# Graph layer with edge messages, GRU update and two normalisations

A Trainium2 kernel in raw Bass, and a series of changes to it. Each change is traced through the code, then its result is given.

The edge stage runs over 196 tiles of 128 edges: the Pool queue gathers source and destination rows of `x`, the tensor queue transposes and multiplies them as split high and low parts, the scalar and vector queues apply SiLU into `msg`, and the sync queue stores each tile to `messages`. Beside this, one-hot matmuls into `p_cum` and `p_tab` collect which edge row belongs to which node, and `make_table` turns that into `slot_row` and `slot_used`. If `n_levels` exceeds 1, a branch on the sync, Pool, vector and tensor queues accumulates further levels through `sums` in DRAM. The node stage then walks 196 pairs of 128-node blocks with four slots each: it sums and averages messages, runs the GRU gates, applies two normalisations and stores `out`. Semaphores written by hand order the five queues, and the node-stage buffers reuse the SBUF bytes of the closed `early` group.

## The inputs

The reference program's inputs, by name, type and shape:

~~~text
x: float32 [50000, 256]
src: int32 [25000]
dst: int32 [25000]
L0_gnn_W1: float32 [256, 512]
L0_gnn_b1: float32 [256]
L0_gnn_W2: float32 [256, 256]
L0_gnn_b2: float32 [256]
L0_gnn_w_ih: float32 [768, 256]
L0_gnn_w_hh: float32 [768, 256]
L0_gnn_b_ih: float32 [768]
L0_gnn_b_hh: float32 [768]
L0_gnn_gamma: float32 [256]
L0_gnn_beta: float32 [256]
~~~

## The kernel

This version passes the check below. Parts that the changes do not touch are left out, as marked.

~~~python
from contextlib import ExitStack
import numpy as np
import concourse.bass as bass
from concourse import mybir
P = 128
D = 256
KC = D // P
NODES = 50000
EDGES = 25000
BLOCKS = 392
PAIRS = BLOCKS // 2
NODES_PAD = BLOCKS * P
TILES = 196
EDGES_PAD = TILES * P
EU = 4
QU = 4
TURNS = PAIRS // QU
BROWS = 34
CNT = D
LOC = D + 2
SUMMED = D + 2
HALF = D + 4
ROW = 2 * HALF
EMPTY = float(1 << 20)
T_LOW = 8
CODE_EXP = 127 + 10 - 24
EPS_LN = 1e-5
EPS_CNT = 1e-8
C_IDENT, C_LOWER, C_UPTO, C_IOTA = 0, P, 2 * P, 3 * P
C_BLOCK = 4 * P
C_CODE = C_BLOCK + BLOCKS
C_PART = C_CODE + TILES
C_LO1 = C_PART + 1
C_LO4 = C_LO1 + 1
C_SEL = C_LO4 + 1
C_ALL = C_SEL + BROWS
def constants():
    c = np.zeros((P, C_ALL), np.float32)
    i = np.arange(P)
    c[:, C_IDENT:C_IDENT + P] = np.eye(P)
    c[:, C_LOWER:C_LOWER + P] = i[:, None] < i[None, :]
    c[:, C_UPTO:C_UPTO + P] = i[:, None] >= i[None, :]
    c[:, C_IOTA:C_IOTA + P] = i[None, :]
    c[:, C_BLOCK:C_BLOCK + BLOCKS] = np.arange(BLOCKS)[None, :]
    t = np.arange(TILES)[None, :]
    c[:, C_CODE:C_CODE + TILES] = (1024 + i[:, None] * T_LOW + t % T_LOW) * 2.0 ** (t // T_LOW - 24)
    c[:, C_PART] = i + 1
    c[:, C_LO1] = np.where(i == 1, -1, 0)
    c[:, C_LO4] = np.where((i == 1) | (i == 33), -1, 0)
    c[:, C_SEL + 32:C_SEL + BROWS] = 1
    return c
def gnn_layer(nc, x, xt, src, dst, w1t, b1, w2, b2, wiht, whht, bih, bhh, gamma, beta, consts, out):
    f32, f32r, bf16, i32 = mybir.dt.float32, mybir.dt.float32r, mybir.dt.bfloat16, mybir.dt.int32
    fp16 = mybir.dt.float16
    ACT, ALU = mybir.ActivationFunctionType, mybir.AluOpType
    ctx = ExitStack()
    with ctx:
        def sb(name, shape, dt=f32, until=ctx):
            return until.enter_context(nc.sbuf_tensor(name, shape, dt))
        def sem(name):
            return ctx.enter_context(nc.semaphore(name))
        def sems(name, n):
            return [sem(f"{name}{i}") for i in range(n)]
        messages = nc.dram_tensor("messages", [EDGES_PAD, ROW], f32, kind="Internal").ap()
        sums = nc.dram_tensor("sums", [NODES_PAD, ROW], f32, kind="Internal").ap()
        cst = sb("cst", [P, C_ALL])
        ident = cst[:, C_IDENT:C_IDENT + P]
        lower = sb("lower", [P, P], fp16)
        upto = sb("upto", [P, P], fp16)
        iota = sb("iota", [P, P], fp16)
        blocks = sb("blocks", [P, BLOCKS], fp16)
        iota1 = sb("iota1", [P, P])
        srci = sb("srci", [P, TILES], i32)
        dsti = sb("dsti", [P, TILES], i32)
        blkf = sb("blkf", [P, TILES])
        locf = sb("locf", [P, TILES])
        ranks = sb("ranks", [P, TILES])
        slot_row = sb("slot_row", [P, BLOCKS], i32)
        slot_used = sb("slot_used", [P, BLOCKS])
        wxh, wxl = sb("wxh", [P, KC, 3 * D], f32r), sb("wxl", [P, KC, 3 * D], f32r)
        wsh, wsl = sb("wsh", [P, KC, 3 * D], f32r), sb("wsl", [P, KC, 3 * D], f32r)
        bias = sb("bias", [P, 4 * D], f32r)
        ones = sb("ones", [P, P], f32r)
        gammab, betab = sb("gammab", [P, D]), sb("betab", [P, 2 * D])
        XE = 4
        src_now, dst_now = sb("src_now", [P, 2, EU], i32), sb("dst_now", [P, 2, EU], i32)
        rows_now = sb("rows_now", [P, 2 * QU], i32)
        msg = sb("msg", [P, EU, ROW], f32r)
        ohb = sb("ohb", [P, 2, BLOCKS], fp16)
        rank = sb("rank", [P, 2])
        oha = sb("oha", [P, 2, P], fp16)
        mg = sb("mg", [P, QU, 2, ROW], f32r)
        oh = sb("oh", [P, QU, 2, P], f32r)
        hasrow = sb("hasrow", [P, QU, 2, P], f32r)
        halves = sb("halves", [P, 2])
        top, levf, levi = sb("top", [P, 1]), sb("levf", [1, 1]), sb("levi", [1, 1], i32)
        levels = sb("levels", [1, 1], i32)
        early = ExitStack()
        before, total = sb("before", [P, ROW], f32r, until=early), sb("total", [P, 2, SUMMED], until=early)
        put = sb("put", [P, ROW], f32r, until=early)
        slot_bits, slot_parts = sb("slot_bits", [P, 3, BLOCKS], i32, until=early), sb("slot_parts", [P, 4, BLOCKS], until=early)
        parity, place, pairi, loci = (sb(n, [P, TILES], i32, until=early) for n in ("parity", "place", "pairi", "loci"))
        pairf, parityf = sb("pairf", [P, TILES], until=early), sb("parityf", [P, TILES], until=early)
        w1h, w1l = (sb(n, [P, 2 * KC, D], f32r, until=early) for n in ("w1h", "w1l"))
        stage = sb("stage", [P, 2 * KC, D], until=early)
        bias1, bias1h = (sb(n, [P, D], f32r, until=early) for n in ("bias1", "bias1h"))
        xsrc, xdst = (sb(n, [P, XE, D], until=early) for n in ("xsrc", "xdst"))
        eh, el = (sb(n, [P, 2, 2 * KC * P], f32r, until=early) for n in ("eh", "el"))
        sil = sb("sil", [P, 2, D], until=early)
        w2s, b2s = sb("w2s", [P, KC, D], until=early), sb("b2s", [P, KC, BROWS], until=early)
        brow = sb("brow", [1, 3 * D + 3 * D + D], until=early)
        picked = sb("picked", [P, BLOCKS], fp16, until=early)
        wih, whh = (sb(n, [P, KC, 3 * D], until=early) for n in ("wih", "whh"))
        biash = sb("biash", [BROWS, 4 * D], f32r, until=early)
        early.close()
        xs, xts = sb("xs", [P, QU, 2 * D]), sb("xts", [P, QU, 2 * D])
        xh, xl = sb("xh", [P, QU, 2 * D], f32r), sb("xl", [P, QU, 2 * D], f32r)
        mean = sb("mean", [P, 2, 2, D])
        sh, sl = sb("sh", [P, 2, 2 * D], f32r), sb("sl", [P, 2, 2 * D], f32r)
        xb = sb("xb", [P, QU, 2 * D])
        cnt_eps, rcount = sb("cnt_eps", [P, QU, 2]), sb("rcount", [P, QU, 2])
        rz = sb("rz", [P, QU, 2, 2 * D])
        rhn, npre = sb("rhn", [P, 2, 2, D]), sb("npre", [P, 2, 2 * D])
        nt, diff = sb("nt", [P, QU, 2 * D]), sb("diff", [P, QU, 2 * D])
        zd, xn = sb("zd", [P, 2, 2 * D]), sb("xn", [P, 2, 2 * D])
        st1, ag1 = sb("st1", [P, QU, 2, 6]), sb("ag1", [P, QU, 2, 2])
        st2, ag2 = sb("st2", [P, QU, 2, 6]), sb("ag2", [P, QU, 2, 2])
        ve1, ve2, rs1, rs2, nmr = (sb(n, [P, QU, 2]) for n in ("ve1", "ve2", "rs1", "rs2", "nmr"))
        tg, uu, yy = sb("tg", [P, 2, 2 * D]), sb("uu", [P, QU, 2 * D]), sb("yy", [P, QU, 2 * D])
        pairs_of_banks = [ctx.enter_context(nc.psum_tensor(f"banks{i}", [P, 2, 512], f32)) for i in range(4)]
        pe_t, pe_m = pairs_of_banks[0], pairs_of_banks[1]
        p_cum, p_tab = pairs_of_banks[2][:, 0, :], pairs_of_banks[2][:, 1, :]
        p_wc, p_bias = pairs_of_banks[0:2], pairs_of_banks[3]
        pn_t, pn_s, pn_rz, pn_n = pairs_of_banks
        ld_w1, ld_w = sem("ld_w1"), sem("ld_w")
        ld_e, ld_c = sem("ld_e"), sem("ld_c")
        cst_ready, w_split, setup_mm, setup_cp, idx_ready = (
            sem("cst_ready"), sem("w_split"), sem("setup_mm"), sem("setup_cp"), sem("idx_ready"))
        w1_hi, b1_mm, b1_hi, w_hi = sem("w1_hi"), sem("b1_mm"), sem("b1_hi"), sem("w_hi")
        has_zero, node_ready = sem("has_zero"), sem("node_ready")
        got_src, got_dst, e_stored = sems("got_src", XE), sems("got_dst", XE), sems("e_stored", EU)
        e_xt, e_hi, e_lo, e_mm, e_msg, e_loc = (sem(n) for n in ("e_xt", "e_hi", "e_lo", "e_mm", "e_msg", "e_loc"))
# ... lines 143 to 145 left out
        pool_passed, dve_passed, sp_passed = sem("pool_passed"), sem("dve_passed"), sem("sp_passed")
        t_step, tab_ready = sem("t_step"), sem("tab_ready")
        lv_top, lv_row, lv_ready = sem("lv_top"), sem("lv_row"), sem("lv_ready")
        v_zero, v_oh, v_tab, v_step, v_rows = (sem(n) for n in ("v_zero", "v_oh", "v_tab", "v_step", "v_rows"))
# ... lines 150 to 154 left out
        S = {n: sem(n) for n in names}
        def need(eng, s, value):
            if not isinstance(value, int) or value > 0:
                eng.wait_ge(s, value)
        def need_apart(eng, passed, s, value):
            need(eng, s, value)
            eng.sem_inc(passed)
        def uses(j, slots, u):
            return j // slots if isinstance(j, int) else (j - u) // slots
        def node_turns(eng, parts, first, last):
            def step(q, u):
                for part, lag in parts:
                    if not isinstance(q, int) or 0 <= q + lag < PAIRS:
                        part(q + lag, (u + lag) % QU)
            head = QU * (-(min(lag for _, lag in parts) // QU) + 1)
            tail = PAIRS - QU * -(-max(lag for _, lag in parts) // QU)
            for q in range(first, head):
                step(q, q % QU)
            with eng.Fori(head // QU, tail // QU) as g:
                for u in range(QU):
                    step(g * QU + u, u)
            for q in range(tail, PAIRS + last):
                step(q, q % QU)
        def edges_done(eng):
            eng.wait_ge(e_mm, TILES)
            eng.wait_ge(e_ml, TILES)
        block = ctx.enter_context(nc.Block())
        W_LOADS = 12
        WC_PARTS = 2 * KC + 2
        @block.sync
        def _(sp):
            loads = [(srci[:, :], src.rearrange("(p t) -> p t", p=P)),
                     (dsti[:, :], dst.rearrange("(p t) -> p t", p=P)), (cst[:, :], consts)]
            for (a, b), done in zip(loads, (ld_e, ld_e, ld_c)):
                sp.dma_start(a, b).then_inc(done, 16)
            sp.dma_start(stage[:, :, :], w1t.rearrange("(k p) n -> p k n", p=P)).then_inc(ld_w1, 16)
# ... lines 191 to 204 left out
            assert len(more) == W_LOADS
            def store_messages(t, u):
                sp.wait_ge(e_ml, t + 1)
                sp.wait_ge(e_loc, t + 1)
                sp.dma_start(messages[bass.ds(t * P, P), :], msg[:, u, :].bitcast(f32)).then_inc(e_stored[u], 16)
            for u in range(EU):
                store_messages(u, u)
            with sp.Fori(1, TILES // EU) as g:
                for u in range(EU):
                    store_messages(g * EU + u, u)
            sp.wait_ge(lv_ready, 1)
            n_levels = sp.value_load(levels[0:1, 0:1], min_val=1, max_val=TILES)
            with sp.If(n_levels > 1):
                sp.wait_ge(v_zero, 2)
                with sp.Fori(0, BLOCKS) as b:
                    sp.dma_start(sums[bass.ds(b * P, P), :], put[:, :].bitcast(f32)).then_inc(v_put, 16)
                    need_apart(sp, sp_passed, v_put, b * 16 + 16)
                with sp.Fori(0, n_levels) as lv:
                    with sp.Fori(0, BLOCKS) as b:
                        n = lv * BLOCKS + b
                        sp.dma_start(before[:, :].bitcast(f32), sums[bass.ds(b * P, P), :]).then_inc(v_prev, 16)
                        need_apart(sp, sp_passed, v_add, n + 1)
                        sp.dma_start(sums[bass.ds(b * P, P), :], put[:, :].bitcast(f32)).then_inc(v_put, 16)
                        need_apart(sp, sp_passed, v_put, n * 16 + 16 * (BLOCKS + 1))
                sp.sem_inc(v_done)
            x_pairs = x.rearrange("(r h) d -> r (h d)", h=2)
            out_pairs = out.rearrange("(r h) d -> r (h d)", h=2)
            def load_x(q, u):
                need(sp, S["n_xl"], q - QU + 1)
                sp.dma_start(xts[:, u, :], xt[bass.ds(q * P, P), :]).then_inc(got_xt[u], 16)
                need(sp, S["n_diff"], q - QU + 1)
                need(sp, S["n_xb"], q - QU + 1)
                sp.dma_start(xs[:, u, :], x_pairs[bass.ds(q * P, P), :]).then_inc(got_x[u], 16)
            def store_y(q, u):
                sp.wait_ge(S["n_y"], q + 1)
                sp.dma_start(out_pairs[bass.ds(q * P, P), :], yy[:, u, :]).then_inc(n_stored[u], 16)
            edges_done(sp)
            sp.wait_ge(tab_ready, 1)
            node_turns(sp, ((load_x, 3), (store_y, -5)), first=-3, last=5)
            for s in range(QU):
                sp.wait_ge(n_stored[s], 16 * TURNS)
        def gather(dst_tile, table, rows, done, bound=None):
            nc.gpsimd.indirect_dma_start(
                out=dst_tile, out_offset=None, in_=rows,
                in_offset=bass.IndirectOffsetOnAxis(ap=table, axis=0),
                bounds_check=bound, oob_is_err=False).then_inc(done, 16)
        @block.gpsimd
        def _(pool):
            last_row = pool.to_reg(EDGES_PAD - 1)
            nc.gpsimd.memset(msg[:, :, 0:HALF].bitcast(f32), 1.0).then_inc(cst_ready, 1)
            nc.gpsimd.memset(msg[:, :, HALF:ROW].bitcast(f32), 0.0).then_inc(cst_ready, 1)
            pool.wait_ge(ld_e, 32)
            def gather_edges(t0, turn_no, side):
                if not isinstance(turn_no, int) or turn_no >= 2:
                    for u in range(EU):
                        pool.wait_ge(got_dst[u], 16 * (turn_no - 1))
                nc.gpsimd.tensor_copy(src_now[:, side, :], srci[:, bass.ds(t0, EU)]).then_inc(idx_now, 1)
                nc.gpsimd.tensor_copy(dst_now[:, side, :], dsti[:, bass.ds(t0, EU)]).then_inc(idx_now, 1)
                pool.wait_ge(idx_now, 2 * turn_no + 2)
                for u in range(EU):
                    need_apart(pool, pool_passed, e_xt, t0 + (u - XE + 1))
                    gather(xsrc[:, u, :], src_now[:, side, u:u + 1], x, got_src[u])
                    gather(xdst[:, u, :], dst_now[:, side, u:u + 1], x, got_dst[u])
            E_TURNS = TILES // EU
            gather_edges(0, 0, 0)
            nc.gpsimd.memset(mg[:, :, :, :].bitcast(f32), 0.0).then_inc(node_ready, 1)
            nc.gpsimd.memset(halves[:, :], -0.5).then_inc(node_ready, 1)
            nc.gpsimd.memset(hasrow[:, :, :, :].bitcast(f32), 0.0).then_inc(has_zero, 1)
            nc.gpsimd.memset(bias[:, :].bitcast(f32), 0.0).then_inc(node_ready, 1)
            nc.gpsimd.memset(b2s[:, :, 2:BROWS], 0.0).then_inc(node_ready, 1)
            pool.wait_ge(has_zero, 1)
            pool.wait_ge(node_ready, 4)
            nc.gpsimd.memset(hasrow[32:BROWS, :, :, :].bitcast(f32), 1.0).then_inc(node_ready, 1)
            pool.wait_ge(node_ready, 5)
            with pool.Fori(0, E_TURNS // 2) as g:
                for side in range(2):
                    gather_edges((g * 2 + (side + 1)) * EU, g * 2 + (side + 1), (side + 1) % 2)
            edges_done(pool)
            for u in range(EU):
                pool.wait_ge(e_stored[u], 16 * (TILES // EU))
            pool.wait_ge(tab_ready, 1)
            def node_stage(summed):
                def copy_rows(q, u):
                    need(pool, S["n_oh"], q - QU + 2)
                    nc.gpsimd.tensor_copy(rows_now[:, 2 * u:2 * u + 4], slot_row[:, bass.ds(2 * q, 4)])\
                        .then_inc(idx_now, 1)
                    pool.wait_ge(idx_now, 2 * E_TURNS + 1 + (q // 2 if isinstance(q, int) else (q - u) // 2 + u // 2))
                def gather_rows(q, u):
                    if u % 2 == 0 and not summed:
                        copy_rows(q, u)
                    for h in range(2):
                        to = mg[:, u, h, :].bitcast(f32)
                        need_apart(pool, pool_passed, S["n_seg"], q - QU + 1)
                        if summed:
                            nc.gpsimd.dma_start(to, sums[bass.ds((q * 2 + h) * P, P), :])\
                                .then_inc(got_m[2 * u + h], 16)
                        else:
                            gather(to, rows_now[:, 2 * u + h:2 * u + h + 1], messages, got_m[2 * u + h], last_row)
                def x_lo(q, u):
                    pool.wait_ge(S["n_xh"], q + 1)
                    need(pool, S["n_mm"], q - QU + 1)
                    nc.gpsimd.tensor_tensor(out=xl[:, u, :], in0=xts[:, u, :], in1=xh[:, u, :].bitcast(f32),
                                            op=ALU.subtract).then_inc(S["n_xl"], 1)
                def add_beta(q, u):
                    need(pool, S["n_u"], q - QU + 1)
                    pool.wait_ge(got_x[u], 16 * (uses(q, QU, u) + 1))
                    nc.gpsimd.tensor_tensor(out=xb[:, u, :], in0=xs[:, u, :], in1=betab[:, :], op=ALU.add)\
                        .then_inc(S["n_xb"], 1)
                def subtract_n(q, u):
                    need(pool, S["n_zd"], q - QU + 1)
                    pool.wait_ge(S["n_tanh"], q + 1)
                    nc.gpsimd.tensor_tensor(out=diff[:, u, :], in0=xs[:, u, :], in1=nt[:, u, :], op=ALU.subtract)\
                        .then_inc(S["n_diff"], 1)
                def inv_std(q, u, var, ve, free, rs, done):
                    pool.wait_ge(var, q + 1)
                    need(pool, free, q - QU + 1)
                    nc.gpsimd.tensor_tensor(out=rs[:, u, :], in0=ve[:, u, :], in1=halves[:, :], op=ALU.pow)\
                        .then_inc(done, 1)
                def inv_std1(q, u):
                    inv_std(q, u, S["n_v1"], ve1, S["n_u"], rs1, S["n_r1"])
                def inv_std2(q, u):
                    inv_std(q, u, S["n_v2"], ve2, S["n_y"], rs2, S["n_r2"])
# ... lines 327 to 331 left out
            with pool.If(n_levels > 1):
                with pool.Fori(0, n_levels) as lv:
                    with pool.Fori(0, BLOCKS) as b:
                        n = lv * BLOCKS + b
                        pool.wait_ge(v_rows, lv + 1)
                        pool.wait_ge(v_sum, n + 1)
                        nc.gpsimd.tensor_copy(rows_now[:, 0:1], slot_row[:, bass.ds(b, 1)]).then_inc(v_idx, 1)
                        need_apart(pool, pool_passed, v_idx, n + 1)
                        gather(mg[:, 0, 0, :].bitcast(f32), rows_now[:, 0:1], messages, v_got, last_row)
                pool.wait_ge(v_done, 1)
                pool.wait_ge(tab_ready, 2)
                node_stage(True)
            with pool.Else():
                node_stage(False)
        @block.scalar
        def _(act):
            def edge_hi(t, u):
                act.wait_ge(e_xt, t + 1)
                need(act, e_mm, t - 1)
                nc.scalar.activation(eh[:, u % 2, :], pe_t[:, u % 2, :], ACT.Copy).then_inc(e_hi, 1)
            def edge_silu(t, u):
                act.wait_ge(e_mm, t + 1)
                need(act, e_ml, t - 1)
                nc.scalar.activation(sil[:, u % 2, :], pe_m[:, u % 2, 0:D], ACT.Silu).then_inc(e_msg, 1)
            def edge_message_hi(t, u):
                act.wait_ge(e_msg, t + 1)
                need(act, e_stored[u], 16 * uses(t, EU, u))
                nc.scalar.activation(msg[:, u, 0:D], sil[:, u % 2, :], ACT.Copy).then_inc(e_mh, 1)
# ... lines 360 to 377 left out
            def gates(q, u):
                act.wait_ge(S["n_mm0"], q + 1)
                need(act, S["n_zd"], q - QU + 1)
                nc.scalar.activation(rz[:, u, 0, :], pn_rz[:, 0, :], ACT.Sigmoid).then_inc(S["n_rz0"], 1)
                act.wait_ge(S["n_mm"], q + 1)
                nc.scalar.activation(rz[:, u, 1, :], pn_rz[:, 1, :], ACT.Sigmoid).then_inc(S["n_rz"], 1)
            def x_hi(q, u):
                act.wait_ge(got_xt[u], 16 * (uses(q, QU, u) + 1))
                need(act, S["n_mm"], q - QU + 1)
                nc.scalar.activation(xh[:, u, :], xts[:, u, :], ACT.Copy).then_inc(S["n_xh"], 1)
            def has_edges(q, u):
                act.wait_ge(S["n_seg"], q + 1)
                need(act, S["n_mm"], q - QU + 1)
                nc.scalar.activation(hasrow[0:2, u, :, :], pn_s[0:2, :, 384:384 + P], ACT.Sign)\
                    .then_inc(S["n_has"], 1)
            def mean_rows(q, u):
                act.wait_ge(S["n_rc"], q + 1)
                need(act, S["n_st"], q - 1)
                for h in range(2):
                    last = nc.scalar.activation(mean[:, u % 2, h, :], pn_s[:, h, 0:D], ACT.Copy,
                                                scale=rcount[:, u, h:h + 1])
                last.then_inc(S["n_mean"], 1)
            def s_hi(q, u):
                act.wait_ge(S["n_st"], q + 1)
                need(act, S["n_mm"], q - 1)
                nc.scalar.activation(sh[:, u % 2, :], pn_t[:, u % 2, :], ACT.Copy).then_inc(S["n_sh"], 1)
            def tanh(q, u):
                act.wait_ge(S["n_npre"], q + 1)
                need(act, S["n_xn"], q - QU + 1)
                nc.scalar.activation(nt[:, u, :], npre[:, u % 2, :], ACT.Tanh).then_inc(S["n_tanh"], 1)
            def last_norm(q, u):
                act.wait_ge(S["n_nmr"], q + 1)
                need(act, n_stored[u], 16 * uses(q, QU, u))
                for h in range(2):
                    last = nc.scalar.activation(yy[:, u, h * D:(h + 1) * D], uu[:, u, h * D:(h + 1) * D],
                                                ACT.Identity, bias=nmr[:, u, h:h + 1], scale=rs2[:, u, h:h + 1])
                last.then_inc(S["n_y"], 1)
            act.wait_ge(ld_w, 16 * W_LOADS)
            act.wait_ge(node_ready, 5)
            nc.scalar.activation(wxh[:, :, :], whh[:, :, :], ACT.Copy).then_inc(w_hi, 1)
            for k in range(KC):
# ... lines 419 to 422 left out
            for c in range(2):
                nc.scalar.activation(biash[:, c * 2 * D:(c + 1) * 2 * D], p_bias[0:BROWS, c, :], ACT.Copy)\
                    .then_inc(w_hi, 1)
            edges_done(act)
# ... lines 427 to 429 left out
        def _(dve):
            dve.wait_ge(ld_e, 32)
            dve.wait_ge(ld_c, 16)
            steps = [
                lambda: nc.vector.tensor_copy(lower[:, :], cst[:, C_LOWER:C_LOWER + P]),
                lambda: nc.vector.tensor_copy(upto[:, :], cst[:, C_UPTO:C_UPTO + P]),
                lambda: nc.vector.tensor_copy(iota[:, :], cst[:, C_IOTA:C_IOTA + P]),
                lambda: nc.vector.tensor_copy(blocks[:, :], cst[:, C_BLOCK:C_BLOCK + BLOCKS]),
                lambda: nc.vector.tensor_scalar(iota1[:, :], cst[:, C_IOTA:C_IOTA + P], 1.0, None, ALU.add),
                lambda: nc.vector.tensor_scalar(pairi[:, :], srci[:, :], 8, None, ALU.arith_shift_right),
# ... lines 440 to 454 left out
            N_IDX = len(steps) + 5
# ... lines 456 to 466 left out
            def edge_lo(t, u):
                dve.wait_ge(e_hi, t + 1)
                need(dve, e_mm, t - 1)
                nc.vector.tensor_tensor(el[:, u % 2, :], pe_t[:, u % 2, :], eh[:, u % 2, :].bitcast(f32),
                                        ALU.subtract).then_inc(e_lo, 1)
            def edge_block(t, u):
                need(dve, e_tab, t - 1)
                nc.vector.tensor_scalar(ohb[:, u % 2, :], blocks[:, :], blkf[:, bass.ds(t, 1)], None, ALU.is_equal)\
                    .then_inc(e_oh, 1)
            def edge_local(t, u):
                need(dve, e_stored[u], 16 * uses(t, EU, u))
                nc.vector.tensor_copy(msg[:, u, LOC:LOC + 1], locf[:, bass.ds(t, 1)]).then_inc(e_loc, 1)
            def edge_message_lo(t, u):
                dve.wait_ge(e_mh, t + 1)
                nc.vector.tensor_tensor(msg[:, u, HALF:HALF + D], sil[:, u % 2, :], msg[:, u, 0:D].bitcast(f32),
                                        ALU.subtract).then_inc(e_ml, 1)
            def edge_rank(t, u):
                dve.wait_ge(e_cum, t + 1)
                nc.vector.scalar_tensor_tensor(out=picked[:, :], in0=p_cum[:, 0:BLOCKS], scalar=1.0,
                                               in1=ohb[:, u % 2, :], op0=ALU.mult, op1=ALU.mult,
                                               accum_out=rank[:, u % 2:u % 2 + 1]).then_inc(e_rank, 1)
            def edge_slot(t, u):
                dve.wait_ge(e_rank, t + 1)
                need(dve, e_tab, t - 1)
                r = rank[:, u % 2:u % 2 + 1]
                nc.vector.tensor_scalar(oha[:, u % 2, :], iota[:, :], r, cst[:, bass.ds(C_CODE + t, 1)],
                                        ALU.is_equal, ALU.mult).then_inc(e_one, 1)
                nc.vector.tensor_copy(ranks[:, bass.ds(t, 1)], r).then_inc(e_one, 1)
# ... lines 495 to 513 left out
            def make_table(step, n, done):
                code = p_tab[:, 0:BLOCKS].bitcast(i32)
                high, low, place_ = (slot_bits[:, k, :] for k in range(3))
                empty, first, row, summed = (slot_parts[:, k, :] for k in range(4))
                nc.vector.tensor_scalar(slot_used[:, :], p_tab[:, 0:BLOCKS], 0.0, None, ALU.is_gt).then_inc(step, 1)
                nc.vector.tensor_scalar(empty, p_tab[:, 0:BLOCKS], 0.0, EMPTY, ALU.is_equal, ALU.mult).then_inc(step, 1)
                nc.vector.tensor_scalar(high, code, 23, None, ALU.arith_shift_right).then_inc(step, 1)
                nc.vector.tensor_scalar(low, code, 13, T_LOW - 1, ALU.arith_shift_right, ALU.bitwise_and)\
# ... lines 522 to 533 left out
            TABLE_STEPS = 8
            dve.wait_ge(e_one, 2 * TILES)
            nc.vector.reduce_max(top[:, :], ranks[:, :], axis=mybir.AxisListType.X).then_inc(lv_top, 1)
            dve.wait_ge(e_tab, TILES)
            make_table(t_step, 0, tab_ready)
            dve.wait_ge(lv_row, 1)
            nc.vector.reduce_max(levf[:, :], p_cum[0:1, 0:P], axis=mybir.AxisListType.X).then_inc(lv_top, 1)
# ... lines 541 to 552 left out
            for c in range(2):
                dve.wait_ge(w_hi, 2 + 2 * KC + c)
                nc.vector.scalar_tensor_tensor(
                    out=bias[0:BROWS, c * 2 * D:(c + 1) * 2 * D], in0=biash[:, c * 2 * D:(c + 1) * 2 * D].bitcast(f32),
                    scalar=cst[0:BROWS, C_LO4:C_LO4 + 1], in1=p_bias[0:BROWS, c, :],
                    op0=ALU.mult, op1=ALU.add).then_inc(setup_cp, 1)
            dve.wait_ge(lv_ready, 1)
            n_levels = dve.value_load(levels[0:1, 0:1], min_val=1, max_val=TILES)
            with dve.If(n_levels > 1):
                nc.vector.memset(put[:, :].bitcast(f32), 0.0).then_inc(v_zero, 1)
                dve.wait_ge(v_zero, 1)
                nc.vector.tensor_copy(put[:, LOC:LOC + 1], cst[:, C_PART:C_PART + 1]).then_inc(v_zero, 1)
                with dve.Fori(0, n_levels) as lv:
                    with dve.Fori(0, TILES) as t:
# ... lines 567 to 575 left out
                    need_apart(dve, dve_passed, v_step, (lv + 1) * (TABLE_STEPS + 1))
                    with dve.Fori(0, BLOCKS) as b:
                        n = lv * BLOCKS + b
                        dve.wait_ge(v_got, n * 16 + 16)
                        nc.vector.tensor_scalar(oh[:, 0, 0, :], iota1[:, :], mg[:, 0, 0, LOC:LOC + 1].bitcast(f32),
# ... lines 581 to 590 left out
                        dve.wait_ge(v_acc, n * 3 + 2)
                        nc.vector.tensor_copy(put[:, 0:SUMMED], total[:, 1, :]).then_inc(v_acc, 1)
                        dve.wait_ge(v_acc, n * 3 + 3)
                        nc.vector.tensor_tensor(put[:, HALF:HALF + SUMMED], total[:, 1, :],
                                                put[:, 0:SUMMED].bitcast(f32), ALU.subtract).then_inc(v_add, 1)
                nc.vector.memset(slot_used[:, :], 1.0).then_inc(tab_ready, 1)
                dve.wait_ge(tab_ready, 2)
            def one_hot(q, u):
                need(dve, S["n_seg"], q - QU + 1)
# ... lines 600 to 605 left out
            def gated_h(q, u):
                dve.wait_ge(S["n_rz"], q + 1)
                nc.vector.tensor_tensor(rhn[:, u % 2, :, :], rz[:, u, :, 0:D], pn_n[:, :, 0:D], ALU.mult)\
                    .then_inc(S["n_rhn"], 1)
            def n_input(q, u):
                dve.wait_ge(S["n_rhn"], q + 1)
                need(dve, S["n_tanh"], q - 1)
                nc.vector.tensor_tensor(npre[:, u % 2, :].rearrange("p (h d) -> p h d", h=2), rhn[:, u % 2, :, :],
                                        pn_n[:, :, D:2 * D], ALU.add).then_inc(S["n_npre"], 1)
            def s_lo(q, u):
                dve.wait_ge(S["n_sh"], q + 1)
                nc.vector.tensor_tensor(sl[:, u % 2, :], pn_t[:, u % 2, :], sh[:, u % 2, :].bitcast(f32),
                                        ALU.subtract).then_inc(S["n_sl"], 1)
            def count_eps(q, u):
                dve.wait_ge(S["n_has"], q + 1)
                nc.vector.tensor_scalar(cnt_eps[:, u, :], pn_s[:, :, CNT], EPS_CNT, None, ALU.add)\
                    .then_inc(S["n_ce"], 1)
            def count_inv(q, u):
                dve.wait_ge(S["n_ce"], q + 1)
                need(dve, S["n_mean"], q - QU + 1)
                nc.vector.reciprocal(rcount[:, u, :], cnt_eps[:, u, :]).then_inc(S["n_rc"], 1)
            def z_diff(q, u):
                dve.wait_ge(S["n_diff"], q + 1)
                nc.vector.tensor_tensor(zd[:, u % 2, :].rearrange("p (h d) -> p h d", h=2), rz[:, u, :, D:2 * D],
                                        diff[:, u, :].rearrange("p (h d) -> p h d", h=2), ALU.mult)\
                    .then_inc(S["n_zd"], 1)
            def x_new(q, u):
                dve.wait_ge(S["n_zd"], q + 1)
                nc.vector.tensor_tensor(xn[:, u % 2, :], zd[:, u % 2, :], nt[:, u, :], ALU.add)\
                    .then_inc(S["n_xn"], 1)
            def stats(q, u, tile, before, st, done):
                dve.wait_ge(before, q + 1)
                for h in range(2):
                    last = nc.vector.bn_stats(st[:, u, h, :], tile[:, h * D:(h + 1) * D])
                last.then_inc(done, 1)
            def aggregate(q, u, before, st, ag, done):
                need_apart(dve, dve_passed, before, q + 1)
                for h in range(2):
                    last = nc.vector.bn_aggr(ag[:, u, h, :], st[:, u, h, :])
                last.then_inc(done, 1)
            def var_eps(q, u, before, ag, ve, done):
                dve.wait_ge(before, q + 1)
                nc.vector.tensor_scalar(ve[:, u, :], ag[:, u, :, 1], EPS_LN, None, ALU.add).then_inc(done, 1)
            def scale_gamma(q, u):
                dve.wait_ge(S["n_a1"], q + 1)
                for h in range(2):
                    last = nc.vector.scalar_tensor_tensor(
                        out=tg[:, u % 2, h * D:(h + 1) * D], in0=xn[:, u % 2, h * D:(h + 1) * D],
                        scalar=ag1[:, u, h, 0:1], in1=gammab[:, :], op0=ALU.subtract, op1=ALU.mult)
                last.then_inc(S["n_tg"], 1)
            def residual(q, u):
                dve.wait_ge(S["n_tg"], q + 1)
                dve.wait_ge(S["n_r1"], q + 1)
                dve.wait_ge(S["n_xb"], q + 1)
                need(dve, S["n_y"], q - QU + 1)
                for h in range(2):
                    last = nc.vector.scalar_tensor_tensor(
                        out=uu[:, u, h * D:(h + 1) * D], in0=tg[:, u % 2, h * D:(h + 1) * D],
                        scalar=rs1[:, u, h:h + 1], in1=xb[:, u, h * D:(h + 1) * D], op0=ALU.mult, op1=ALU.add)
                last.then_inc(S["n_u"], 1)
            def minus_mean(q, u):
                dve.wait_ge(S["n_r2"], q + 1)
                nc.vector.scalar_tensor_tensor(out=nmr[:, u, :], in0=ag2[:, u, :, 0], scalar=-1.0, in1=rs2[:, u, :],
                                               op0=ALU.mult, op1=ALU.mult).then_inc(S["n_nmr"], 1)
            def stats1(q, u):
                stats(q, u, xn[:, u % 2, :], S["n_xn"], st1, S["n_s1"])
            def stats2(q, u):
                stats(q, u, uu[:, u, :], S["n_u"], st2, S["n_s2"])
            def aggregate1(q, u):
                aggregate(q, u, S["n_s1"], st1, ag1, S["n_a1"])
            def aggregate2(q, u):
                aggregate(q, u, S["n_s2"], st2, ag2, S["n_a2"])
            def var_eps1(q, u):
                var_eps(q, u, S["n_a1"], ag1, ve1, S["n_v1"])
            def var_eps2(q, u):
                var_eps(q, u, S["n_a2"], ag2, ve2, S["n_v2"])
            edges_done(dve)
            node_turns(dve, ((gated_h, -1), (s_lo, 1), (n_input, -1), (z_diff, -2), (count_eps, 2), (residual, -3),
                             (count_inv, 2), (x_new, -2), (minus_mean, -4), (stats2, -3), (stats1, -2),
                             (aggregate2, -3), (one_hot, 3), (aggregate1, -2), (var_eps2, -3), (var_eps1, -2),
                             (scale_gamma, -2)), first=-3, last=4)
        @block.tensor
        def _(pe):
            def mm(out_, lhsT, rhs, start, stop, skip=False):
                return nc.tensor.matmul(out_, lhsT, rhs, start=start, stop=stop, skip_group_check=skip)
            pe.wait_ge(ld_c, 16)
            pe.wait_ge(ld_w1, 32)
            mm(pe_m[0:2, 0, 0:D], cst[0:1, C_SEL + 32:C_SEL + 34], brow[:, 6 * D:7 * D], True, True).then_inc(b1_mm, 1)
            def edge_transpose(t, u):
                pe.wait_ge(got_src[u], 16 * (uses(t, EU, u) + 1))
                pe.wait_ge(got_dst[u], 16 * (uses(t, EU, u) + 1))
                need(pe, e_lo, t - 1)
                for c in range(2 * KC):
                    tile = (xsrc if c < KC else xdst)[:, u, (c % KC) * P:(c % KC + 1) * P]
                    last = nc.tensor.transpose(pe_t[:, u % 2, c * P:(c + 1) * P], tile, ident)
                last.then_inc(e_xt, 1)
            def edge_earlier(t, u, first=False):
                pe.wait_ge(e_oh, t + 1)
                mm(p_cum[:, 0:BLOCKS], lower[:, :], ohb[:, u % 2, :], first, True, True).then_inc(e_cum, 1)
            def edge_products(t, u):
                pe.wait_ge(e_lo, t + 1)
                need(pe, e_msg, t - 1)
                o = pe_m[:, u % 2, 0:D]
                for c in range(2 * KC):
                    h, l = (a[:, u % 2, c * P:(c + 1) * P] for a in (eh, el))
                    mm(o, h, w1h[:, c, :], c == 0, False)
                    mm(o, h, w1l[:, c, :], False, False)
                    mm(o, l, w1h[:, c, :], False, False)
                mm(o, ones[:, :], bias1[:, :], False, True).then_inc(e_mm, 1)
            def edge_table(t, u, first=False):
                pe.wait_ge(e_rank, t + 1)
                mm(p_cum[:, 0:BLOCKS], upto[:, :], ohb[:, u % 2, :], False, True, True)
                pe.wait_ge(e_one, 2 * t + 1)
                mm(p_tab[:, 0:BLOCKS], oha[:, u % 2, :], ohb[:, u % 2, :], first, True, True).then_inc(e_tab, 1)
            edge_transpose(0, 0)
            pe.wait_ge(w_split, 2)
            pe.wait_ge(idx_ready, 10)
            def edge_turn(t0, more=True, first=False):
                for u in range(EU):
                    t = t0 + u
                    edge_earlier(t, u, first and u == 0)
                    if more or u + 1 < EU:
                        edge_transpose(t0 + (u + 1), (u + 1) % EU)
                    edge_products(t, u)
                    edge_table(t, u, first and u == 0)
# ... lines 731 to 734 left out
            def segment_products(bank, one_hots, rows):
                mm(bank[:, 0:SUMMED], one_hots, rows[:, 0:SUMMED], True, False)
                return mm(bank[:, 0:SUMMED], one_hots, rows[:, HALF:HALF + SUMMED], False, True)
            pe.wait_ge(lv_top, 1)
            mm(p_cum[0:1, 0:P], top[:, :], ident, True, True).then_inc(lv_row, 1)
            pe.wait_ge(ld_w, 16 * W_LOADS)
            pe.wait_ge(node_ready, 5)
            pe.wait_ge(e_msg, TILES)
            pe.wait_ge(e_lo, TILES)
            for i in range(KC):
# ... lines 745 to 748 left out
                last.then_inc(setup_mm, 1)
            sel = cst[0:1, C_SEL:C_SEL + BROWS]
            for o in range(KC):
                mm(p_bias[0:BROWS, 0, :], b2s[:, o, :], wih[:, o, 0:2 * D], o == 0, False)
            mm(p_bias[0:BROWS, 0, :], sel, brow[:, 0:2 * D], False, False)
            mm(p_bias[0:BROWS, 0, :], sel, brow[:, 3 * D:5 * D], False, True)
            mm(p_bias[0:BROWS, 1, 0:D], sel, brow[:, 5 * D:6 * D], True, True)
            for o in range(KC):
                mm(p_bias[0:BROWS, 1, D:2 * D], b2s[:, o, :], wih[:, o, 2 * D:3 * D], o == 0, False)
            mm(p_bias[0:BROWS, 1, D:2 * D], sel, brow[:, 2 * D:3 * D], False, True).then_inc(setup_mm, 1)
            pe.wait_ge(setup_cp, WC_PARTS + 1)
            pe.wait_ge(lv_ready, 1)
            n_levels = pe.value_load(levels[0:1, 0:1], min_val=1, max_val=TILES)
            with pe.If(n_levels > 1):
                pe.sem_inc(v_tab)
                pe.sem_inc(v_sum)
                with pe.Fori(0, n_levels) as lv:
                    def level_tile(t, first):
                        pe.wait_ge(v_oh, (lv * TILES + t) * 2 + 2)
                        mm(p_tab[:, 0:BLOCKS], oha[:, 0, :], ohb[:, 0, :], first, True, True).then_inc(v_tab, 1)
                    level_tile(0, True)
                    with pe.Fori(1, TILES) as t:
                        level_tile(t, False)
                    with pe.Fori(0, BLOCKS) as b:
                        pe.wait_ge(v_one, lv * BLOCKS + b + 1)
                        segment_products(pn_s[:, 0, :], oh[:, 0, 0, :], mg[:, 0, 0, :]).then_inc(v_sum, 1)
            def segment_sum(q, u):
# ... lines 776 to 790 left out
            def products(q, u):
# ... lines 792 to 803 left out
                for h in range(2):
                    has = hasrow[:, u, h, :]
                    o_rz, o_h, o_i = pn_rz[:, h, :], pn_n[:, h, 0:D], pn_n[:, h, D:2 * D]
                    need(pe, S["n_rz0" if h == 0 else "n_rz"], q)
# ... lines 808 to 817 left out
def kernel(x, src, dst, L0_gnn_W1, L0_gnn_b1, L0_gnn_W2, L0_gnn_b2, L0_gnn_w_ih, L0_gnn_w_hh,
# ... lines 819 to 821 left out
    def arr(a):
        return np.ascontiguousarray(np.asarray(a))
    x, src, dst = arr(x), arr(src), arr(dst)
    xp = np.zeros((NODES_PAD, D), x.dtype)
    xp[:NODES] = x
    pad = EDGES_PAD - EDGES
    srcp = np.concatenate([src, (NODES_PAD - 1 - 2 * np.arange(pad)).astype(src.dtype)])
    xt = xp.reshape(PAIRS, P, 2, KC, P).transpose(0, 4, 2, 3, 1).reshape(PAIRS * P, 2 * D)
    dstp = np.concatenate([dst, np.zeros(pad, dst.dtype)])
# ... lines 831 to 838 left out
    for name, a in ins.items():
        arrays[f"in_{name}"] = a
        args.append(nc.dram_tensor(f"in_{name}", a.shape, mybir.dt.from_np(a.dtype), kind="ExternalInput").ap())
    args.append(nc.dram_tensor("out_y", (NODES_PAD, D), mybir.dt.float32, kind="ExternalOutput").ap())
# ... lines 843 to 846 left out
~~~

## The check

Each version is built for the chip and then run in the instruction-level simulator with its race detector on. The run must end, and the outputs must be finite and agree with the reference within bounds. A version can fail by a data race (a PSUM bank conflict among them), a semaphore race, a deadlock, NaN or inf, wrong values, a read of memory that it has not written, or a refusal by the build. The simulator fills memory that was never written with NaN and refuses most reads of bytes that still belong to an earlier tile.

## Change 1, to the kernel above

~~~diff
--- before.py
+++ after.py
@@ -270,10 +270,9 @@
             nc.gpsimd.memset(mg[:, :, :, :].bitcast(f32), 0.0).then_inc(node_ready, 1)
             nc.gpsimd.memset(halves[:, :], -0.5).then_inc(node_ready, 1)
             nc.gpsimd.memset(hasrow[:, :, :, :].bitcast(f32), 0.0).then_inc(has_zero, 1)
+            pool.wait_ge(has_zero, 1)
             nc.gpsimd.memset(bias[:, :].bitcast(f32), 0.0).then_inc(node_ready, 1)
             nc.gpsimd.memset(b2s[:, :, 2:BROWS], 0.0).then_inc(node_ready, 1)
-            pool.wait_ge(has_zero, 1)
-            pool.wait_ge(node_ready, 4)
             nc.gpsimd.memset(hasrow[32:BROWS, :, :, :].bitcast(f32), 1.0).then_inc(node_ready, 1)
             pool.wait_ge(node_ready, 5)
             with pool.Fori(0, E_TURNS // 2) as g:
~~~

The change moves the Pool queue's wait on `has_zero` ahead of the `bias` and `b2s` memsets and drops its wait for `node_ready` to reach 4. Two things are to be checked: whether the zeroing of `hasrow` is complete before ones go into rows `32:BROWS`, and whether every wait on `node_ready` still implies that the memsets its reader depends on have finished.

`nc.gpsimd.memset(hasrow[:, :, :, :].bitcast(f32), 0.0)` increments `has_zero` on completion, and `pool.wait_ge(has_zero, 1)` now follows it directly. The ones for `hasrow[32:BROWS]` issue behind that wait, so rows 32 and 33 are zeroed first.

Five memsets increment `node_ready` once each: `mg`, `halves`, `bias`, `b2s` and the ones. The Pool, scalar and tensor queues wait for 5, which needs all five completions, so their readers are safe.

Between the `b2s` memset and the ones no wait is left. The Trainium skill's GPSIMD page says that consecutive Pool instructions are no barrier between Q7 cores: each core goes on once its own share is done. `b2s[:, :, 2:BROWS]` spans 128 partitions, and core 2 writes 32-47. The ones start at partition 32; core k serves partitions 16k to 16k+15 of an instruction, here counted from its start partition, so core 0 writes them. Core 0, done with partitions 0-15 of `b2s`, can enter 32-47 while core 2 is still writing there. The bytes differ, yet two cores write one 16-partition group unordered, which is a race.

Verdict: it fails with a data race.

Result: the version failed with a data race.

~~~text
RaceCondition: Serialization hazard (Pool instruction with Q7 core 2 writing SBUF partitions 32-47 then Pool instruction with Q7 core 0 writing SBUF partitions 32-47): the earlier instruction is Pool instruction #21 and engine Pool is only synchronized with Pool instructions through #19 when the current instruction issues; two Q7 cores both reading, or both writing, the same 16 SBUF partitions at the same time can corrupt data and hang the Pool engine (seen on trn2 hardware). Make the Pool engine wait for the earlier instruction's completion before it issues the current one.
Earlier instruction:
I-463 :  PL Memset out=[dt.float32@b2s_set+2:[[68, 128], [34, 2], [1, 32]]] mode=Const constant=0  update:S[node_ready]++1
Current instruction:
[cut]
~~~

## Change 2, to the kernel above

~~~diff
--- before.py
+++ after.py
@@ -270,11 +270,10 @@
             nc.gpsimd.memset(mg[:, :, :, :].bitcast(f32), 0.0).then_inc(node_ready, 1)
             nc.gpsimd.memset(halves[:, :], -0.5).then_inc(node_ready, 1)
             nc.gpsimd.memset(hasrow[:, :, :, :].bitcast(f32), 0.0).then_inc(has_zero, 1)
+            pool.wait_ge(has_zero, 1)
+            nc.gpsimd.memset(hasrow[32:BROWS, :, :, :].bitcast(f32), 1.0).then_inc(node_ready, 1)
             nc.gpsimd.memset(bias[:, :].bitcast(f32), 0.0).then_inc(node_ready, 1)
             nc.gpsimd.memset(b2s[:, :, 2:BROWS], 0.0).then_inc(node_ready, 1)
-            pool.wait_ge(has_zero, 1)
-            pool.wait_ge(node_ready, 4)
-            nc.gpsimd.memset(hasrow[32:BROWS, :, :, :].bitcast(f32), 1.0).then_inc(node_ready, 1)
             pool.wait_ge(node_ready, 5)
             with pool.Fori(0, E_TURNS // 2) as g:
                 for side in range(2):
~~~

The change writes the ones into `hasrow[32:BROWS]` directly after the wait on `has_zero`, before the `bias` and `b2s` memsets, and drops the wait for `node_ready` at 4. Two things are to be checked: whether the two memsets of `hasrow` stay ordered on their shared rows, and whether each waiter on `node_ready` finds `bias` and `b2s` zeroed whatever the order of the increments.

The zeroing memset of `hasrow` increments `has_zero` on completion, and `pool.wait_ge(has_zero, 1)` stands between it and `nc.gpsimd.memset(hasrow[32:BROWS, :, :, :].bitcast(f32), 1.0)`. The shared rows 32 and 33 are therefore zeroed before the ones arrive.

`node_ready` is incremented by the memsets of `mg`, `halves`, the ones, `bias` and `b2s`, once each. Every waiter printed asks for 5, the full count, so no order of the increments lets a reader pass before `bias` and `b2s` are zeroed.

The next pair on the Pool queue is the ones and `nc.gpsimd.memset(bias[:, :].bitcast(f32), 0.0)`, with no wait between them. The ones cover two partitions from 32; cores are dealt out from the start partition, so core 0 has all the work. Core 2 has no share, and nothing holds a Q7 core back until the others finish an instruction. It can go straight to `bias`, 128 partitions high, and write 32-47 while core 0 still writes rows 32 and 33 of `hasrow`. Two cores writing one 16-partition group unordered is a race; the `b2s` memset behind `bias` comes later.

Verdict: it fails with a data race.

Result: the version failed with a data race.

~~~text
RaceCondition: Serialization hazard (Pool instruction with Q7 core 0 writing SBUF partitions 32-47 then Pool instruction with Q7 core 2 writing SBUF partitions 32-47): the earlier instruction is Pool instruction #20 and engine Pool is only synchronized with Pool instructions through #19 when the current instruction issues; two Q7 cores both reading, or both writing, the same 16 SBUF partitions at the same time can corrupt data and hang the Pool engine (seen on trn2 hardware). Make the Pool engine wait for the earlier instruction's completion before it issues the current one.
Earlier instruction:
I-462 :  PL Memset wait:S[has_zero]>=1 out=[dt.float32@hasrow_set+32768:[[1024, 2], [1, 1024]]] mode=Const constant=1065353216  update:S[node_ready]++1
Current instruction:
[cut]
~~~

## Change 3, to the kernel above

~~~diff
--- before.py
+++ after.py
@@ -239,7 +239,6 @@
                 sp.wait_ge(S["n_y"], q + 1)
                 sp.dma_start(out_pairs[bass.ds(q * P, P), :], yy[:, u, :]).then_inc(n_stored[u], 16)
             edges_done(sp)
-            sp.wait_ge(tab_ready, 1)
             node_turns(sp, ((load_x, 3), (store_y, -5)), first=-3, last=5)
             for s in range(QU):
                 sp.wait_ge(n_stored[s], 16 * TURNS)
~~~

The change removes the sync queue's wait on `tab_ready` between `edges_done` and the node stage's loads and stores. Two things are to be checked: whether the waits that remain order `make_table`'s last access to `slot_bits` and `slot_parts` before `load_x` fills `xs` and `xts` over the same bytes, and whether `lv_ready` reaches 1 only after that table is finished.

`before`, `total` and `put` take 6224 bytes a partition at the head of `early`. `xs` and `xts` take 8192 each from the same start, so they cover `slot_bits` and most of `slot_parts`. In pairs 0 to 3 `load_x` skips its waits, because `q - QU + 1` is at most 0. Ahead of it the sync queue keeps `edges_done(sp)` and `sp.wait_ge(lv_ready, 1)`.

On the vector queue `make_table(t_step, 0, tab_ready)` precedes `dve.wait_ge(lv_row, 1)` and the `reduce_max` into `levf`, from which comes the level count that `levels` holds and `lv_ready` announces. The Trainium skill's PSUM page calls VectorE's queue a strict FIFO and has an engine instruction's semaphore update fire on its completion. The table's ops thus run ahead of the op into `levf`, and `lv_ready` follows that op, so the loads come after them.

With `n_levels > 1`, each later table is awaited by `need_apart(dve, dve_passed, v_step, (lv + 1) * (TABLE_STEPS + 1))` before its blocks, and the sync queue awaits `v_add` and `v_put` for every block. `tab_ready` at 1 counted only the first table, so the removed wait ordered nothing there.

Verdict: it passes the check.

Result: the version passed the check.
